# A change to a kernel

A Trainium2 kernel in raw Bass. Each change is traced through the code before it is run; then its result is given, and at the end why.

## The inputs

From the reference program:

~~~python
kernel_name = 'mk_vit_tower_d1_tok_img512_r4_0ab9c4'
~~~

The reference program's inputs, by name, type and shape:

~~~text
x: float32 [128, 3, 224, 224]
L0_tok_W: float32 [128, 2352]
L0_tok_b: float32 [128]
L0_tok_class_token: float32 [1, 128]
L0_tok_pos_embed: float32 [65, 128]
L0_attn_W_c: float32 [256, 128]
L0_ffn_ln_in_g: float32 [128]
L0_ffn_ln_in_b: float32 [128]
L0_ffn_router_w: float32 [128, 16]
L0_ffn_router_b: float32 [16]
L0_ffn_ew1: float32 [16, 128, 512]
L0_ffn_eb1: float32 [16, 512]
L0_ffn_ew2: float32 [16, 512, 128]
L0_ffn_eb2: float32 [16, 128]
L0_ffn_sw1: float32 [128, 256]
L0_ffn_sb1: float32 [256]
L0_ffn_sw2: float32 [256, 128]
L0_ffn_sb2: float32 [128]
L0_ffn_ff_ln_g: float32 [128]
L0_ffn_ff_ln_b: float32 [128]
L0_ffn_ff_w1: float32 [128, 512]
L0_ffn_ff_b1: float32 [512]
L0_ffn_ff_w2: float32 [512, 128]
L0_ffn_ff_b2: float32 [128]
~~~

## The kernel

This version passes the check below. Parts that the changes do not touch are left out, as marked.

~~~python
from contextlib import ExitStack
import numpy as np
import concourse.bass as bass
from concourse import mybir
F32 = mybir.dt.float32
F32R = mybir.dt.float32r
BF16 = mybir.dt.bfloat16
U32 = mybir.dt.uint32
I32 = mybir.dt.int32
ALU = mybir.AluOpType
ACT = mybir.ActivationFunctionType
AX = mybir.AxisListType
P = 128
# ... lines 14 to 16 left out
SEQ = NP * NP
# ... lines 18 to 23 left out
GROUPS = PATCH_TILES // GT
TOKENS = TILES * P
E, DH, DS = 16, 512, 256
# ... lines 27 to 31 left out
EROWS = 256
EH = EROWS // P
CAP = -(-TOKENS // EROWS) * EROWS + EROWS
# ... lines 35 to 38 left out
SLOTS = []
# ... lines 40 to 44 left out
HALF = [1] * E + [h for h, _ in SLOTS]
EXPERT_TILES = len(HALF)
SPARE_TILES = 2
FIRST, DYN = 4, EXPERT_TILES - E
R_FROM, W3_AT = 20, 10
SPARE_AT = E * CAP + EROWS
ZROWS = SPARE_AT + SPARE_TILES * EROWS
# ... lines 52 to 75 left out
ZW = D + 2
# ... lines 77 to 83 left out
def constants():
    c = np.zeros((P, C_END), np.float32)
    c[:, C_ID:C_ID + P] = np.eye(P)
    row = np.arange(P) % SEQ
    c[:, C_MASK:C_MASK + SEQ] = np.arange(SEQ)[None] < row[:, None]
    c[:, C_MASK + SEQ - 1] = 1
    c[:, C_CLS] = row == SEQ - 1
    c[:, C_KEEP] = row != SEQ - 1
    c[:, C_IOTA:C_IOTA + E] = np.arange(E)
    c[:, C_PREF:C_PREF + P] = np.arange(P)[:, None] < np.arange(P)[None]
    c[:, C_BASE:C_BASE + E] = np.arange(E) * CAP
# ... lines 95 to 102 left out
def build(nc, consts, x, tok_w, tok_b, cls_tok, pos, w_c, ln_g, ln_b, r_w, r_b, ew1, eb1, ew2, eb2,
          sw1, sb1, sw2, sb2, f_g, f_b, fw1, fb1, fw2, fb2, out):
    with ExitStack() as ctx:
# ... lines 106 to 111 left out
        z_rows = dram("z_rows", [ZROWS, ZW])
        y_tok = dram("y_tok", [TOPK * TOKENS + 2 * EROWS, D])
# ... lines 114 to 131 left out
        ejb = sb("ejb", [P, EXPERT_TILES])
# ... lines 133 to 158 left out
        ehT = [carve(EC * EROWS).rearrange("p (c r) -> p c r", c=EC) for _ in range(2)]
        h2T = [carve(EROWS) for _ in range(2)]
# ... lines 161 to 165 left out
        zin = [carve(EH * ZW).rearrange("p (h d) -> p h d", h=EH) for _ in range(4)]
# ... lines 167 to 176 left out
        parts = sb("parts", [P, 4 * W + 4 * EROWS], F32R)
        w1h, w1l = ([parts[:, (2 * c + u) * W:(2 * c + u + 1) * W] for u in range(2)] for c in range(2))
        h2h, h2l = ([parts[:, 4 * W + (2 * c + u) * EROWS:4 * W + (2 * c + u + 1) * EROWS] for u in range(2)] for c in range(2))
# ... lines 180 to 232 left out
        dstf = sb("dstf", [P, EXPERT_TILES * EH])
# ... lines 234 to 252 left out
        ejc = sb("ejc", [1, EXPERT_TILES], I32)
        rowj = sb("rowj", [1, EXPERT_TILES], I32)
# ... lines 255 to 292 left out
        tails_first, tails_zeroed = sem("tails_first"), sem("tails_zeroed")
        tail_ready, ejb_done, ejt_ready, tej_done = sem("tail_ready"), sem("ejb_done"), sem("ejt_ready"), sem("tej_done")
        w1_loaded = [sem(f"w1_loaded{u}") for u in range(FIRST)]
        w1_low, w1_high, w1f_ready = sem("w1_low"), sem("w1_high"), sem("w1f_ready")
        w2_loaded = [sem(f"w2_loaded{u}") for u in range(4)]
        zin_loaded = [sem(f"zin_loaded{u}") for u in range(4)]
        tin_done, h2T_ready, up_done, eh_ready = sem("tin_done"), sem("h2T_ready"), sem("up_done"), sem("eh_ready")
        w1h_ready, w1l_ready, h2h_ready, h2l_ready = sem("w1h_ready"), sem("w1l_ready"), sem("h2h_ready"), sem("h2l_ready")
        down_done, eb2_loaded, yout_ready = sem("down_done"), sem("eb2_loaded"), sem("yout_ready")
        y_free = [sem(f"y_free{u}") for u in range(2)]
        y_quarter = [sem(f"y_quarter{u}") for u in range(4)]
        w3_loaded, r_loaded = sem("w3_loaded"), sem("r_loaded")
        ht_loaded = [sem(f"ht_loaded{i}") for i in range(GROUPS + 1)]
        dstf_ready = sem("dstf_ready")
# ... lines 307 to 339 left out
        def pairs_to(j):
            return sum(1 for h in HALF[:j + 1] if h == EH)
        def stores_to(j):
            return 16 * sum(HALF[E + j % 2:j + 1:2])
        def quarter(j):
            return j % 4 // 2, j % 2
        def singles_to(j):
            return sum(1 for h in HALF[E:j + 1] if h == 1)
# ... lines 348 to 361 left out
        def row_numbers(eng, src):
            return nc.values_load_multi_w_load_instructions(src, engines=[eng.engine], min_val=0, max_val=ZROWS - EROWS)[1]
        def zero_tails(eng, lo, hi):
            eng.wait_ge(tail_ready, 1)
            for n in range(lo, hi, 4):
                for row in row_numbers(eng, tail[0:1, n:n + 4]):
                    eng.dma_start(z_rows[bass.ds(row, EROWS)].rearrange("(p h) d -> p h d", p=P), zsrc)\
                       .then_inc(tails_first if n < FIRST else tails_zeroed, 16)
        block = ctx.enter_context(nc.Block())
        @block.sync
        def _(sp):
            def load_x(g, k, u):
                for b in range(u * HIMG, (u + 1) * HIMG):
                    if isinstance(g, int) and g < 2:
                        for eng_zeroed, order in ((gap_zeroed_dve, DVE_GAPS), (gap_zeroed_pool, POOL_GAPS)):
                            if (g, b) in order:
                                sp.wait_ge(eng_zeroed, order.index((g, b)) + 1)
                    dst = xb[k][0:KROWS].rearrange("p (b n w) -> p b n w", b=GIMG, n=NP)[:, b]
                    for c in range(CH):
                        src = x[bass.ds(g * GIMG + b, 1), c].rearrange("o (n y) w -> y (o n) w", y=PATCH)
                        sp.dma_start(dst[c:KROWS:CH], src).then_inc(x_loaded[k][u], 16)
            def reload_x(g, k, u):
                sp.wait_ge(xact_ready, units_before(g - 2, u + 1))
                load_x(g, k, u)
            def stores(r, k, h, nt=GT):
                tile = r * GT - GT if nt == GT else PATCH_TILES
                sp.wait_ge(hT_ready, r + 1)
                sp.dma_start(ht_dram[:, bass.ds(tile, nt)],
                             hT[:, 0:nt * P].rearrange("p (t c) -> p t c", t=nt)).then_inc(hT_free, 16)
                sp.wait_ge(r_ready, r + 1)
                sp.dma_start(r_dram[:, bass.ds(tile, nt)], rr[:, 0:nt]).then_inc(r_free, 16)
            sp.dma_start(cst[:, :], consts).then_inc(ld_id, 16)
            sp.dma_start(wnat, tok_w.rearrange("h (c y x) -> h c y x", c=CH, y=PATCH)).then_inc(ld_w, 16)
            load_x(0, 0, 0)
            load_x(0, 0, 1)
            load_x(1, 1, 0)
            load_x(1, 1, 1)
            def step(g, k, h, nt=GT):
                reload_x(g + 2, k, 0)
                stores(g - 1, 1 - k, h - 1 + k, nt)
                reload_x(g + 2, k, 1)
            reload_x(2, 0, 0)
            reload_x(2, 0, 1)
            step(1, 1, 0, nt=1)
            for g in range(2, GROUPS - 2):
                one(step, g)
            def load_ht(i):
                q, nt = SH_ORDER[i], sh_tiles(i)
                sp.wait_ge(hT_free, 16 * (q + 2) if nt == GT else 16)
                if i >= EARLY + 2:
                    sp.wait_ge(htl_ready, i - 1)
                sp.dma_start(ht_in(i).rearrange("p (t c) -> p t c", t=nt),
                             ht_dram[:, q * GT:q * GT + nt]).then_inc(ht_loaded[i], 16)
            sp.wait_ge(xact_ready, units_before(GROUPS - 1, 0))
            for dst, src in ((sw1_t, sw1), (sw2_t, sw2.rearrange("(c p) d -> p c d", p=P)),
                             (sbq[:, :], sb2.partition_broadcast(P))):
                sp.dma_start(dst, src).then_inc(sh_loaded, 16)
            def load_w1(e, done):
                sp.dma_start(w1all[:, e * W:(e + 1) * W], ew1[e]).then_inc(done, 16)
            for i in range(FIRST_HT):
                load_ht(i)
            for e in range(FIRST):
                load_w1(e, w1_loaded[e])
            one(stores, GROUPS - 3)
            sp.wait_ge(memset_done, 1)
            for i in range(FIRST_HT, EARLY):
                load_ht(i)
            for e in range(FIRST, W1_LOW):
                load_w1(e, w1_low)
            one(stores, GROUPS - 2)
            sp.wait_ge(xact_ready, units_before(GROUPS, 0))
            for j in range(4):
                sp.dma_start(w2b[j], ew2[j].rearrange("(c p) d -> p c d", p=P)).then_inc(w2_loaded[j], 16)
            sp.wait_ge(xunit_used, units_before(GROUPS, 0))
            sp.dma_start(eb2_rows, eb2.rearrange("e d -> (e d)").partition_broadcast(P)).then_inc(eb2_loaded, 16)
            one(stores, GROUPS - 1)
            one(stores, GROUPS)
            zero_tails(sp, 0, FIRST)
            def second_weight(j):
                ex = j if j < E else sp.value_load(ejc[0:1, j:j + 1], min_val=0, max_val=E - 1)
# ... lines 442 to 458 stand in the diff
                sp.wait_ge(r_free, 16 * (GROUPS + 1))
                sp.wait_ge(hT_free, 16 * (GROUPS + 1))
                for dst, src in ((fw1_t, fw1), (fw2_t, fw2.rearrange("(c p) d -> p c d", p=P)),
                                 (fbq[:, :], fb2.partition_broadcast(P))):
                    sp.dma_start(dst, src).then_inc(w3_loaded, 16)
# ... lines 464 to 484 stand in the diff
            def store_out(q):
                sp.wait_ge(out_ready, q + 2)
                for i in range(2):
                    sp.dma_start(images[bass.ds(q, 1), i, 1:SEQ + 1].rearrange("o s t d -> (o s) t d"),
                                 res3[i * SEQ:(i + 1) * SEQ, bass.ds(q * GT, GT)]).then_inc(out_stored, 16)
            def store_cls():
                sp.wait_ge(out_ready, GROUPS + 2)
                sp.dma_start(out[:, 0], res3[:, PATCH_TILES]).then_inc(out_stored, 16)
            def load_gat(q, k, nt=GT):
                if not (isinstance(q, int) and q < 2):
                    sp.wait_ge(mix_done, q - 1)
                src = y_tok[0:TOPK * TOKENS].rearrange("(p t k) d -> p t (k d)", p=P, k=TOPK)
                sp.dma_start(gat[k][:, 0:nt].rearrange("p t k d -> p t (k d)"), src[:, bass.ds(q * GT, nt)])\
                  .then_inc(gat_loaded[k], 16)
            def step3(q, k, h):
                load_gat(q + 5, 1 - k)
                store_out(q)
            for i in range(EARLY + 2, GROUPS + 1):
                load_ht(i)
            for k in range(2):
                sp.wait_ge(y_free[k], stores_to(EXPERT_TILES - 2 + k))
            for q in range(2):
                load_gat(q, q)
            for q in range(2, 5):
                load_gat(q, q % 2)
            step3(0, 0, 0)
            groups(sp, 1, GROUPS - 5, step3)
            load_gat(GROUPS, 0, 1)
            for q in range(GROUPS - 5, GROUPS):
                store_out(q)
            store_cls()
            sp.wait_ge(out_stored, 16 * (2 * GROUPS + 1))
        @block.scalar
        def _(act):
            loads = [(vecs[V_EB1:V_EB2], eb1.rearrange("e (c p) -> (e c) p", p=P)),
                     (vecs[V_EB2:V_SB1], eb2), (vecs[V_SB1:V_SB2], sb1.rearrange("(c p) -> c p", p=P)),
                     (vecs[V_SB2:V_FB1], sb2.unsqueeze(0)), (vecs[V_FB1:V_FB2], fb1.rearrange("(c p) -> c p", p=P)),
                     (vecs[V_FB2:V_LG], fb2.unsqueeze(0)), (vecs[V_LG:V_LB], ln_g.unsqueeze(0)),
                     (vecs[V_LB:V_FG], ln_b.unsqueeze(0)), (vecs[V_FG:V_FB], f_g.unsqueeze(0)),
                     (vecs[V_FB:V_TB], f_b.unsqueeze(0)), (vecs[V_TB:V_END], tok_b.unsqueeze(0)),
                     (pos_t[0:SEQ], pos[1:SEQ + 1]), (pos_t[SEQ:P], pos[1:SEQ + 1]),
                     (hcls[:, :], cls_tok[0].partition_broadcast(P)), (pos0, pos[0].partition_broadcast(P)),
                     (wc[:, :, :], w_c.rearrange("(k f) o -> f k o", k=2)), (rw[:, :], r_w),
                     (rb[:, :], r_b.partition_broadcast(P))]
            assert len(loads) == N_LOADS
            for dst, src in loads:
                act.dma_start(dst, src).then_inc(ld_const, 16)
            act.wait_ge(ld_w, 16)
            act.wait_ge(pads_zeroed, 1)
            for c in range(1, CH):
                act.activation(wlaid[:, c:KROWS:CH], wnat[:, c, :, 0:MAIN], ACT.Copy).then_inc(w_laid, 1)
            for b in range(W_TILES):
                n = min(4, MAIN - 4 * b)
                act.wait_ge(wp_t, b + 1)
                act.activation(wp[:, 4 * b:4 * b + n].rearrange("p x h -> p (x h)"), bank[b][:, 0:n * P], ACT.Copy)\
                   .then_inc(wp_ready, 1)
            def copy_units(g, k, lo, hi):
                for n in range(lo, hi):
                    u, i = divmod(n, UNITS)
                    for j in range(len(BLOCKS)):
                        if 4 * i <= j * EXTRA < 4 * i + 4:
                            act.wait_ge(block_moved, g * (HALVES * len(BLOCKS)) + (u * len(BLOCKS) + j + 1))
                    if n >= UNITS or not (isinstance(g, int) and g == 0):
                        act.wait_ge(xunit_used, units_before(g, u - 1) + (i + 1))
                    src = half(k, u)
                    if i < QUADS:
                        ins = act.activation(xquad[i].rearrange("p q t j -> p t q j"),
                                             src[:, :, 4 * i:4 * i + 4].rearrange("p t (q j) -> p t q j", j=2), ACT.Copy)
                    else:
                        ins = act.activation(xlast[:, :], src[:, :, MAIN - 1], ACT.Copy)
                    ins.then_inc(xact_ready, 1)
            def take_patch(g):
                act.wait_ge(xunit_used, units_before(g, HALVES))
                act.activation(hF[:, :], pa[:, :], ACT.Identity, bias=col(V_TB)).then_inc(hF_ready, 1)
            def take_x(g):
                act.wait_ge(t2_done, g + 1)
                act.activation(xT, t2[:, :], ACT.Copy)
                act.activation(xs[:, :, 0:SEQ - 1], t2[:, :].rearrange("p (i s) -> p i s", s=SEQ)[:, :, 0:SEQ - 1],
                               ACT.Copy).then_inc(xT_ready, 1)
            def take_z(g, k, h, nt=GT):
# ... lines 565 to 608 left out
            def exp_table():
                act.activation(spare[:, :], neghalf[:, 0:1], ACT.Exp)
            def body(g, k, h, ahead=2, nt=GT, lead=False, fill=False):
                def high(lo, hi):
                    if ahead:
                        copy_units(g + 1, 1 - k, lo, hi)
                def high_next(lo, hi):
                    if ahead > 1:
                        copy_units(g + 2, k, lo, hi)
                high(4, 5)
                if fill:
                    shared(0)
                    shared(1)
                take_x(g)
                high(5, 7)
                if fill:
                    shared(2)
                    exp_table()
                take_v(g)
                take_s(g)
                high(7, 9)
                if lead:
                    ht_high(0)
                    ht_high(1)
                if fill:
                    shared(3)
                take_a(g)
                high(9, 10)
                if fill:
                    shared(4)
                take_z(g, k, h, nt)
                high(10, 12)
                take_r(g, k, h, nt)
                if fill:
                    exp_table()
                route_b(g, nt)
                if ahead:
                    take_patch(g + 1)
                high_next(0, 1)
                take_w(g + 1)
                high_next(1, 4)
            copy_units(0, 0, 0, UNITS)
            act.wait_ge(setup_t, 1)
            act.activation(cols[:, :], bank[7][:, 0:V_END], ACT.Copy).then_inc(cols_ready, 1)
            act.wait_ge(setup_t, 2)
            act.activation(xclsT, bank[7][:, P:2 * P], ACT.Copy).then_inc(xclsT_ready, 1)
            act.activation(xs[:, :, SEQ - 1], bank[7][:, P:P + GIMG], ACT.Copy)
            act.wait_ge(cols_ready, 1)
            take_w(0, 1)
            copy_units(0, 0, UNITS, HALVES * UNITS)
            copy_units(1, 1, 0, 1)
            take_patch(0)
            copy_units(1, 1, 1, 4)
            body(0, 0, 0, nt=1)
            groups(act, 1, GROUPS - 3, body)
            one(body, GROUPS - 3)
            body(GROUPS - 2, 0, GROUPS // 2 - 1, ahead=1, lead=True)
            act.wait_ge(neghalf_set, 1)
            body(GROUPS - 1, 1, GROUPS // 2 - 1, ahead=0, fill=True)
            shared(5)
            shared(6)
            sh_silu(FILL)
            one(take_z, GROUPS)
            ht_high(FILL + 2)
            exp_table()
            route_b(GROUPS)
            one(take_r, GROUPS)
            for i in range(FILL + 1, EARLY - 3):
                shared(i)
            act.wait_ge(memset_done, 1)
            zero_tails(act, SP_TAILS, E)
            shared(EARLY - 3)
            sh_silu(EARLY - 2)
            sh_silu(EARLY - 1)
            def take_in(j):
                if j >= 2 and HALF[j - 2] == EH:
                    act.wait_ge(h2l_ready, pairs_to(j - 2))
                elif j >= 2:
                    act.wait_ge(up_done, (j - 1) * EC)
                act.wait_ge(tin_done, j + 1)
# ... lines 689 to 694 stand in the diff
                ex = j if j < E else act.value_load(ejc[0:1, j:j + 1], min_val=0, max_val=E - 1)
                w = HALF[j] * P
                for c in range(EC):
                    act.wait_ge(up_done, j * EC + c + 1)
                    if c == 0 and j >= 2:
# ... lines 700 to 711 stand in the diff
                act.wait_ge(u_done, n + 1)
                act.activation(dst[:, 0:w], bank[b][:, 0:w], ACT.Silu, bias=bias).then_inc(u_used, 1)
            def z_in(q, nt=GT):
                act.wait_ge(tz_done, q + 1)
                act.activation(h4T[:, 0:nt * P], bank[5][:, 0:nt * P], ACT.Identity, scale=col(V_FG), bias=col(V_FB))
                act.activation(h4h[:, 0:nt * P], bank[5][:, 0:nt * P], ACT.Identity, scale=col(V_FG), bias=col(V_FB))\
                   .then_inc(h4T_ready, 1)
            def z_norm(q, k, nt=GT):
                act.wait_ge(nmr_ready, q + 1)
                if not (isinstance(q, int) and q == 0):
                    act.wait_ge(tz_done, q)
                for t in range(nt):
                    ins = act.activation(z4[:, t], moe[k][:, t], ACT.Identity, scale=rstd1[:, t:t + 1], bias=nmr[:, t:t + 1])
                ins.then_inc(z4_ready, 1)
            def ff_silu(q, n, lo, hi, nt=GT):
                for c in range(lo, hi):
                    silu3(n + c, FF_BANK[c], ffs[:, c], col(V_FB1 + c), nt * P)
            ht_high(EARLY)
            ht_high(EARLY + 1)
            for i in range(EARLY, GROUPS - 1):
                shared(i)
            sh_silu(GROUPS - 1)
            sh_silu(GROUPS)
            z_norm(0, 0)
            z_in(0)
            def step3(q, k, h, z1=GT, now=GT):
                if z1:
                    z_norm(q + 1, 1 - k, z1)
                ff_silu(q, q * EC, 0, EC, now)
                if z1:
                    z_in(q + 1, z1)
            groups(act, 0, GROUPS - 2, step3)
            one(step3, GROUPS - 2)
            step3(GROUPS - 1, 1, GROUPS // 2 - 1, z1=1)
            step3(GROUPS, 0, GROUPS // 2, z1=0, now=1)
        @block.gpsimd
        def _(pool):
            pool.memset(neghalf[:, :], -0.5).then_inc(neghalf_set, 1)
            pool.wait_ge(neghalf_set, 1)
            for n in range(8):
                zero_gap(pool, *POOL_GAPS[n], gap_zeroed_pool)
            pool.wait_ge(wp_t, W_TILES)
            zero_gap(pool, *POOL_GAPS[8], gap_zeroed_pool)
            pool.wait_ge(gap_zeroed_pool, len(POOL_GAPS))
            def rstd(var_ready, n, dst, var, ready):
                pool.wait_ge(var_ready, n)
                pool.tensor_tensor(dst, var, neghalf[:, 0:var.shape[1]], ALU.pow).then_inc(ready, 1)
            pool.wait_ge(memset_done, 1)
            for u in range(2):
                at = SPARE_AT + u * EROWS
                pool.dma_start(z_rows[at:at + EROWS].rearrange("(p h) d -> p h d", p=P), zsrc).then_inc(z_free[u], 16)
            rstd(cls_var, 1, rstd1[:, 0:1], var1[:, 0:1], cls_rstd)
            def scatter(r, k, nt=GT, first=0):
                pool.wait_ge(z_ready, r + 1)
                pool.wait_ge(pos_ready, r + 1)
                plain(pool)
                for t in range(first, nt):
                    for s in range(TOPK):
                        n = t * TOPK + s
                        pool.indirect_dma_start(z_rows, bass.IndirectOffsetOnAxis(posg[k][:, n:n + 1], 0),
                                                z[k][:, t], None).then_inc(z_free[k], 16)
            def norms(g):
                rstd(var1_ready, g + 1, rstd1[:, :], var1[:, :], rstd1_ready)
                rstd(var2_ready, g + 1, rstd2[:, :], var2[:, :], rstd2_ready)
            def step(g, k, h):
                norms(g)
                scatter(g - 1, 1 - k)
            norms(0)
            norms(1)
            scatter(0, 0, 1)
            groups(pool, 2, GROUPS, step)
            scatter(GROUPS - 1, 1, 1)
            rstd(var2_ready, GROUPS + 1, rstd2[:, :], var2[:, :], rstd2_ready)
            scatter(GROUPS - 1, 1, GT, 1)
            scatter(GROUPS, 0)
            def store_y(j):
                pool.wait_ge(yout_ready, j + 1)
                plain(pool)
                if j < E:
                    u, i = quarter(j)
                    pool.indirect_dma_start(y_tok, bass.IndirectOffsetOnAxis(dsti[u][:, i:i + 1], 0),
                                            yout[u][:, i], None).then_inc(y_quarter[j % 4], 16)
                    return
                for i in range(HALF[j]):
                    pool.indirect_dma_start(y_tok, bass.IndirectOffsetOnAxis(dsti[j % 2][:, i:i + 1], 0),
                                            yout[j % 2][:, i], None).then_inc(y_free[j % 2], 16)
            for j in range(EXPERT_TILES):
                store_y(j)
            def norms3(q, k, h, nt=GT):
# ... lines 801 to 804 left out
                res = r_res[:, bass.ds(q * GTOK, nt * D)].rearrange("p (t d) -> p t d", t=nt)
# ... lines 806 to 811 left out
        def _(dve):
# ... lines 813 to 861 left out
            link(dve.tensor_copy(rowj[0:1, 0:E], cst[0:1, C_BASE:C_BASE + E]))
# ... lines 863 to 911 left out
            def body(r, k, h_, nt=GT, attn=True, ahead=2, lead=False, fill=False):
# ... lines 913 to 980 left out
                dve.tensor_copy(z[k][:, 0:nt, D:D + 1], cst[:, bass.ds(tile + C_TOK, nt)].unsqueeze(2))
# ... lines 982 to 1036 left out
                w_out = w_all[:, bass.ds(slot, nk)].rearrange("p (t k) -> p t k", k=TOPK)
# ... lines 1038 to 1061 left out
            def split_w1(j):
                ex = dve.value_load(ejc[0:1, j:j + 1], min_val=0, max_val=E - 1)
                w1 = w1all[:, bass.ds(ex * W, W)]
                if HALF[j] == 1:
# ... lines 1066 to 1077 left out
            def table_counts():
# ... lines 1079 to 1081 left out
                tlink(dve.tensor_scalar(nti[:, 1], cnti[:, :], EROWS.bit_length() - 1, None, ALU.arith_shift_right))
# ... lines 1083 to 1093 left out
            def table_places():
# ... lines 1095 to 1098 left out
                dve.tensor_scalar(step_row[:, :], step_row[:, :], float(EROWS), float(CAP), ALU.mult, ALU.add)
# ... lines 1100 to 1102 left out
                dve.tensor_scalar(tj[:, :], tj[:, :], slot(S_PAIR), float(-EROWS), ALU.subtract, ALU.mult)
                tlink(dve.tensor_reduce(ejo[:, 0:1], cumo[:, :], AX.X, ALU.add))
            def table_rows():
                dve.scalar_tensor_tensor(out=tj[:, :], in0=ejp[:, 0:1], scalar=float(CAP), in1=tj[:, :], op0=ALU.mult, op1=ALU.add)
# ... lines 1107 to 1109 left out
                tlink(dve.scalar_tensor_tensor(out=kk[:, :], in0=np_[:, 0:1], scalar=float(EROWS), in1=kk[:, :],
# ... lines 1111 to 1116 left out
            def table_out():
                dve.wait_ge(tej_done, 1)
                tlink(dve.tensor_scalar(ejc[:, E:], bank[TEJ_BANK][0:1, 0:DYN], float(E - 1), None, ALU.min))
                tlink(dve.tensor_copy(rowj[:, E:], bank[TEJ_BANK][0:1, P:P + DYN]))
# ... lines 1121 to 1129 left out
            def rows_out(j):
                ex = j if j < E else dve.value_load(ejc[0:1, j:j + 1], min_val=0, max_val=E - 1)
                n, nh = j % 2, HALF[j]
                bias = eb2_rows[:, bass.ds(ex * D, D)]
                if j < E:
# ... lines 1135 to 1137 left out
                    dve.wait_ge(dstf_ready, j + 1)
# ... lines 1139 to 1141 left out
                    dve.tensor_tensor(yout[u][:, i], bank[5 + n][:, 0:D], bias, ALU.add).then_inc(yout_ready, 1)
# ... lines 1143 to 1148 left out
                dve.wait_ge(dstf_ready, j + 1)
# ... lines 1150 to 1152 left out
                dve.tensor_tensor(yout[n][:, 0:nh], bank[5 + n][:, 0:nh * D].rearrange("p (h d) -> p h d", h=nh),
                                  bc(bias.unsqueeze(1), [P, nh, D]), ALU.add).then_inc(yout_ready, 1)
            def split_rows(j):
                n, nh = j % 2, HALF[j]
# ... lines 1157 to 1160 left out
                dve.scalar_tensor_tensor(out=dstf[:, j * EH:j * EH + nh].unsqueeze(2), in0=zin[j % 4][:, 0:nh, D + 1:ZW],
                                         scalar=ejb[:, j:j + 1], in1=zin[j % 4][:, 0:nh, D:D + 1],
                                         op0=ALU.is_equal, op1=ALU.add).then_inc(dstf_ready, 1)
# ... lines 1164 to 1170 left out
            def step2(j):
                if j + 1 < EXPERT_TILES:
                    split_rows(j + 1)
                if E + 2 <= j + 2 < EXPERT_TILES:
# ... lines 1175 to 1199 left out
            for j in range(EXPERT_TILES):
                if j == E - 5:
                    dve.wait_ge(w1_low, 16 * (W1_LOW - FIRST))
                    dve.wait_ge(w1_high, 16 * (E - W1_LOW))
                    for e in range(FIRST):
                        dve.wait_ge(w1_loaded[e], 16)
                step2(j)
            dve.wait_ge(up_done, EXPERT_TILES * EC)
            ht_low(EARLY)
            ht_low(EARLY + 1)
            rows_out(EXPERT_TILES - 1)
            def add_rows(q, k, s, nt, done):
                for t in range(nt):
                    sh = sh_res[:, bass.ds(q * GTOK + t * D, D)]
                    w = w_all[:, bass.ds(q * (GT * TOPK) + (t * TOPK + s), 1)]
# ... lines 1215 to 1248 left out
            def out3(q, k, nt=GT):
                dve.wait_ge(res_ready, q + 1)
                dve.wait_ge(ffd_done, q + 1)
                res = r_res[:, bass.ds(q * GTOK, nt * D)].rearrange("p (t d) -> p t d", t=nt)
# ... lines 1253 to 1290 left out
        def _(pe):
# ... lines 1292 to 1451 left out
            def t_in(j):
                pe.wait_ge(zin_loaded[j % 4], j // 4 * 16 + 16)
                if j > 0:
                    pe.wait_ge(h2T_ready, j)
                for i in range(HALF[j]):
                    ins = pe.transpose(bank[TIN_BANK][:, i * P:(i + 1) * P], zin[j % 4][:, i, 0:D], ident)
                ins.then_inc(tin_done, 1)
            def up(j):
                n, w = j % 2, HALF[j] * P
                if HALF[j] == EH:
# ... lines 1462 to 1464 left out
                else:
                    pe.wait_ge(h2T_ready, j + 1)
                    if j < FIRST:
                        pe.wait_ge(w1_loaded[j], 16)
                    elif j < W1_LOW:
                        pe.wait_ge(w1_low, 16 * (W1_LOW - FIRST))
# ... lines 1471 to 1482 left out
            def down(j):
                n = j % 2
                pe.wait_ge(w2_loaded[j % 4], j // 4 * 16 + 16)
                if j > 1:
                    pe.wait_ge(yout_ready, j - 1)
                pe.wait_ge(eh_ready, j * EC + EC)
                for i in range(HALF[j]):
# ... lines 1490 to 1502 left out
            for j in range(EXPERT_TILES):
                if j + 1 < EXPERT_TILES:
# ... lines 1505 to 1510 left out
            down(EXPERT_TILES - 1)
# ... lines 1512 to 1533 left out
            pe.wait_ge(yout_ready, EXPERT_TILES)
# ... lines 1535 to 1569 left out
~~~

## The check

Each version is built for the chip and then run in the instruction-level simulator with its race detector on. The run must end, and the outputs must be finite and agree with the reference within bounds. A version can fail by a data race, a semaphore race, a deadlock, NaN or inf, wrong values, a read of memory that it has not written, or a refusal by the build. The simulator fills memory that was never written with NaN and refuses most reads of bytes that still belong to an earlier tile.

## Change 1, to the kernel above

~~~diff
--- before.py
+++ after.py
@@ -442,17 +442,15 @@
                 sp.wait_ge(down_done, j - 3)
                 sp.dma_start(w2b[j % 4], ew2[bass.ds(ex, 1)].rearrange("o (c p) d -> p (o c) d", p=P))\
                   .then_inc(w2_loaded[j % 4], 16)
-            def expert_rows(j):
-                row = j * CAP if j < E else sp.value_load(rowj[0:1, j:j + 1], min_val=0, max_val=ZROWS - EROWS)
-                sp.wait_ge(dstf_ready, j - 3) if j >= 4 else None
-                sp.dma_start(zin[j % 4][:, 0:HALF[j]], z_rows[bass.ds(row, HALF[j] * P)].rearrange("(p h) d -> p h d", p=P))\
-                  .then_inc(zin_loaded[j % 4], 16)
+            def first_rows(j):
+                sp.dma_start(zin[j][:, 0:1], z_rows[j * CAP:j * CAP + P].rearrange("(p h) d -> p h d", p=P))\
+                  .then_inc(zin_loaded[j], 16)
             zero_tails(sp, FIRST, SP_TAILS)
             sp.wait_ge(tails_first, 16 * FIRST)
             sp.wait_ge(z_free[0], 16 + 16 * TOPK + 16 * TOPK * GT * GROUPS // 2)
             sp.wait_ge(z_free[1], 16 + 16 * TOPK * GT * GROUPS // 2)
             for j in range(FIRST):
-                expert_rows(j)
+                first_rows(j)
             for e in range(W1_LOW, E):
                 load_w1(e, w1_high)
             def last_stage_loads():
@@ -464,21 +462,19 @@
                 load_ht(EARLY)
                 load_ht(EARLY + 1)
                 sp.wait_ge(htl_ready, EARLY)
-            sp.wait_ge(tails_zeroed, 16 * (E - FIRST))
-            expert_rows(FIRST)
             for j in range(FIRST, EXPERT_TILES):
                 if j == W3_AT:
                     last_stage_loads()
                 g = (j - R_FROM) // 4
+                if j % 4 == 0 and 0 <= g <= GROUPS:
+                    sp.wait_ge(yout_ready, j - 3)
                 if j % 4 == 0 and 0 <= g < GROUPS:
                     sp.dma_start(r_res[:, g * GTOK:(g + 1) * GTOK].rearrange("p (t d) -> p t d", t=GT),
                                  r_dram[:, g * GT:(g + 1) * GT]).then_inc(r_loaded, 16)
                 if j % 4 == 0 and g == GROUPS:
                     sp.dma_start(r_res[:, PATCH_TILES * D:], r_dram[:, PATCH_TILES]).then_inc(r_loaded, 16)
-                if j + 1 == E:
+                if j == E:
                     sp.wait_ge(tab_ready, 1)
-                if j + 1 < EXPERT_TILES:
-                    expert_rows(j + 1)
                 second_weight(j)
             images = out.rearrange("(g t i) s d -> g i s t d", t=GT, i=2)
             res3 = r_res.rearrange("p (t d) -> p t d", d=D)
@@ -689,6 +685,11 @@
                 w = HALF[j] * P
                 act.activation(h2T[j % 2][:, 0:w], bank[TIN_BANK][:, 0:w], ACT.Identity, scale=col(V_LG), bias=col(V_LB))\
                    .then_inc(h2T_ready, 1)
+            def expert_rows(j):
+                row = j * CAP if j < E else act.value_load(rowj[0:1, j:j + 1], min_val=0, max_val=ZROWS - EROWS)
+                act.wait_ge(dstf_ready, j - 3)
+                act.dma_start(zin[j % 4][:, 0:HALF[j]], z_rows[bass.ds(row, HALF[j] * P)].rearrange("(p h) d -> p h d", p=P))\
+                   .then_inc(zin_loaded[j % 4], 16)
             def silus(j):
                 if j + 1 < EXPERT_TILES:
                     take_in(j + 1)
@@ -700,12 +701,16 @@
                         act.wait_ge(down_done, j - 1)
                     act.activation(ehT[j % 2][:, c, 0:w], bank[1 + c][:, 0:w], ACT.Silu, bias=cols[:, bass.ds(ex * EC + c, 1)])\
                        .then_inc(eh_ready, 1)
+                if j == 0:
+                    act.wait_ge(tails_zeroed, 16 * (E - FIRST))
+                if FIRST <= j + 4 < EXPERT_TILES:
+                    expert_rows(j + 4)
             act.wait_ge(memset_done, 1)
             act.wait_ge(neghalf_set, 1)
             act.activation(spare[:, :], neghalf[:, 0:1], ACT.Silu)
             take_in(0)
             for j in range(EXPERT_TILES):
-                if j == E:
+                if j == E - 4:
                     act.wait_ge(tab_ready, 1)
                 silus(j)
             def silu3(n, b, dst, bias, w):
~~~

### Trace

1. The hunks, in order.
   - SP `expert_rows` becomes `first_rows(j)`, for tiles 0 to 3 only: `zin[j][:, 0:1]`, `z_rows[j*CAP : j*CAP+P]`, `zin_loaded[j]`.
   - The SP loop loses its wait on `tails_zeroed`, `expert_rows(FIRST)` and `expert_rows(j + 1)`.
   - SP gains `yout_ready >= j - 3` before the `r_res` loads. Its `tab_ready` wait moves from trip 15 to trip 16.
   - ACT gains `expert_rows(j)`: `rowj`, `dstf_ready`, `zin[j % 4]`, `zin_loaded[j % 4]`.
   - ACT `silus(j)` ends with `expert_rows(j + 4)`. A `tails_zeroed` wait comes first at j = 0. ACT's `tab_ready` wait moves from 16 to 12.

2. Do the first loads keep their shape? `HALF` is 1 for j < 16, so the old code also used `0:1` and P rows at `j * CAP`. With h = 1, the rearrange gives [128, 1, ZW] on both sides. The old code skipped the `dstf_ready` wait for j < 4. The waits on `tails_first` and both `z_free` stay in front. Nothing changes for these four.

3. Which tiles does ACT load? j = 0 loads tile 4, j = 1 loads tile 5, j = 12 loads tile 16, and j = EXPERT_TILES - 5 loads the last tile. The guard stops the rest. Tiles 0 to 3 come from SP, so each tile is loaded once. PE waits for `j // 4 * 16 + 16`: tile 4 needs `zin_loaded[0]` at 32, which is SP's 16 plus ACT's 16.

4. Can the increments on one `zin_loaded` mix? ACT issues tile 4 after `take_in(1)`, which waits for `tin_done >= 2`. PE reached that only after `t_in(0)` passed `zin_loaded[0] >= 16`. SP's increment is complete by then, so the two DMAs on slot 0 are never in flight together. DVE's use of slot 0 is closed by `dstf_ready >= 1`. For a middle trip, tile 12 in slot 0 is issued in `silus(8)`, after `tin_done >= 10` and `dstf_ready >= 9`, so tile 8's load has been consumed.

5. Is a `zin` slot overwritten while it is read? Its readers are PE's transposes in `t_in(j)` and DVE's `split_rows(j)`. Load j + 4 follows `take_in(j + 1)` with `tin_done >= j + 2`, and `t_in(j)` precedes that in PE order, with matmuls completing in program order. The wait inside is `dstf_ready >= (j + 4) - 3 = j + 1`, which is the increment of `split_rows(j)`, on the instruction that reads `zin[j % 4]`. Both readers are done. For the last load, j = EXPERT_TILES - 5 still runs `take_in(j + 1)`, so the same line holds.

6. Are the `z_rows` bytes written before ACT reads them? The scatters increment `z_free`, which SP waits for. ACT's first row load follows `tin_done >= 2`. That follows PE's wait on `zin_loaded[1]`, from a DMA that SP issued after both `z_free` waits and `tails_first`. The scatter completions thus reach ACT by a chain of semaphores.
   The other tails have 12 increments of 16 on `tails_zeroed`, from SP (`FIRST` to `SP_TAILS`) and ACT (`SP_TAILS` to `E`). ACT waits for 16 * 12 before tile 4. The full count is needed, so the shared semaphore is sound. Dynamic tiles also reach back through that wait.

7. Can the `tails_zeroed` wait hang? SP issues `zero_tails(sp, FIRST, SP_TAILS)` before `first_rows`, and ACT issues its own share before `take_in(0)`. Neither depends on a later ACT instruction. It closes.

8. `rowj` for tiles >= 16: the first `act.value_load(rowj...)` is for tile 16 in `silus(12)`, and `tab_ready >= 1` is waited for just before `silus(12)`. Later `ejc` loads on ACT fall after the same wait. On SP the first `ejc` load is `second_weight(16)`, and the new wait is at the top of trip 16. No earlier SP trip reads the table now. Both tables are covered, provided `tab_ready` follows both writes. That line is left out, but the former SP loads relied on it for both.

9. Does ACT's earlier `tab_ready` wait form a cycle? ACT stands before `silus(12)`, having done `silus(11)` with `take_in(12)` and the load of tile 15. PE can run `up(12)`, since `h2T_ready` is at 13, and `down(11)`. DVE can complete `rows_out(10)`. A `table_out` up to `rows_out(10)` is reachable; one after `rows_out(12)` would need `eh_ready` of tile 12 and would hang.
   The calls to `table_out` and the tej transposes are in lines left out (1175 to 1199, 1505 to 1510). The printed evidence is indirect: DVE waits for all of `w1all` at j = `E - 5` = 11, while the printed `split_w1` condition covers only tiles from 18. Tiles 16 and 17 must be split elsewhere, and a split reads `ejc`. That points to a table finished near or before trip 11. This remains a residual doubt, with no printed line making a cycle.

10. Does the row prefetch distance starve anyone? Tile j + 4 is issued in `silus(j)`, and its first consumers are `t_in(j + 4)` and `split_rows(j + 4)` in `step2(j + 3)`. `dstf_ready >= j + 1` comes from `step2(j - 1)`, whose `split_rows(j)` needs tile j, loaded in `silus(j - 4)`. Every dependency points backward.

11. The waits that left SP: `dstf_ready` also paced the `r_res` loads. At j = 20 the preceding row loads had waited for `dstf_ready >= 17`. The new `yout_ready >= 17` means `rows_out(16)` is finished, and in `step2` order `split_rows(17)` precedes that, so it is at least as strong. Its producer needs `w2_loaded` of tile 16, issued by `second_weight(16)` four trips earlier, so SP does not block itself. At j = 24 the value is 21, needing tile 20's weights, issued in trip 20. The final `g == GROUPS` load has the wait too, through `0 <= g <= GROUPS`.
   At `W3_AT` = 10, SP keeps `down_done >= 6` from `second_weight(9)` and the `r_free` and `hT_free` waits. Where `fw1_t` lies is left out. The lost `dstf_ready` concerns `zin` reads.

12. Engine rules: ACT may issue a plain HWDGE copy from HBM to SBUF with equal dtypes, as the Trainium skill's page on DMA allows. ACT already uses `value_load` and dynamic `dma_start` in `zero_tails`. The run of 128 rows, or 256 for pairs, keeps the partition in dim 0. No space is added.

13. Weighing: the riskiest new access is ACT's reload of `zin[j % 4]`, closed by `act.wait_ge(dstf_ready, j - 3)` together with `tin_done` in `take_in(j + 1)`. The remaining doubt is the unseen place of `table_out` against the wait at tile 12, where a hang would be the failure. The forecast is that the version passes.

Verdict before the run: it passes the check (chance of passing: 84 in 100).

### Result

The version passed the check.

## Why change 1 passed

A near version failed with a semaphore race:

~~~text
SemaphoreRace: DVE (I-9650) waits for semaphore $203 r_loaded >= 16, which can be met by SP (I-877) (incremented it to 16) and also by SP (I-938) (incremented it to 32): on hardware the wait may pass after either.
~~~

From that version to this one:

~~~diff
--- before.py
+++ after.py
@@ -467,4 +467,6 @@
                     last_stage_loads()
                 g = (j - R_FROM) // 4
+                if j % 4 == 0 and 0 <= g <= GROUPS:
+                    sp.wait_ge(yout_ready, j - 3)
                 if j % 4 == 0 and 0 <= g < GROUPS:
                     sp.dma_start(r_res[:, g * GTOK:(g + 1) * GTOK].rearrange("p (t d) -> p t d", t=GT),
~~~

The place most likely to break is the shared counter `r_loaded`. SP raises it by 16 for each `r_res` load, at j = 20, 24 and so on.

The near version lacks only `sp.wait_ge(yout_ready, j - 3)`. Its message says DVE's wait for `r_loaded >= 16` can be met by the increment to 16 and also by the one to 32. Nothing ordered the second load after DVE's first wait, nor after the increment that this wait counted.

Before the change, the removed `expert_rows(j + 1)` ordered it. On trip 20 it loaded tile 21 on SP's queue, behind the first `r_res` load; PE waits for that tile before `down(19)`, which `down_done >= 20` on trip 23 covers. Moving row loads to ACT removed that. What stayed, `down_done >= 20` on trip 23, was not enough.

The new line makes SP wait for `yout_ready >= 21` at j = 24, so for DVE's `rows_out(20)`. DVE's first `r_loaded` wait is in left-out lines. That it stands before that point is likely, and the pass agrees.

The rule that an increment which a wait did not count must be ordered after the wait, or after the increments that the wait counted, comes from the check and the message. The Trainium skill's DMA page gives the chip's reason: with two DMAs in flight on one semaphore, early engine completions of the second can fill the count. That harm on a chip is not run.

The trace in hindsight. The deciding place is step 11, and it is incomplete. It compares `yout_ready` with the old `dstf_ready` and finds it "at least as strong", but never asks which `r_loaded` increment a DVE wait can meet.

Step 11 is incomplete in "The lost `dstf_ready` concerns `zin` reads": the near version shows that the row loads moved off SP also kept the `r_loaded` increments apart. Its counts hold: 17 at j = 20, 21 at j = 24, `down_done >= 6` at trip 10.

Step 13 names the `zin` reload as riskiest; the message points to `r_loaded`.

Steps 8, 9 and 11 rest partly on left-out lines: the increment of `tab_ready`, the place of `table_out`, the place of `rows_out`. The pass settles step 9's doubt about a hang in the simulator.

To carry over. When loads move from one queue to another, list every later DMA on the old queue that their waits also held back. For each semaphore such DMAs share, check that the next increment is still ordered after the consumer's previous wait, or after the increments that this wait counted.
